# A change to a kernel

A Trainium2 kernel in raw Bass. Each change is traced through the code before it is run; then its result is given, and at the end why.

## The inputs

From the reference program:

~~~python
kernel_name = 'mk_early_fusion_d1_tok_img1024_r4_36e84a'
~~~

The reference program's inputs, by name, type and shape:

~~~text
x: float32 [16, 3, 128, 128]
txt: float32 [16, 128, 256]
L0_tok_W: float32 [256, 768]
L0_tok_b: float32 [256]
L0_attn_alpha: float32 []
L0_attn_Wq: float32 [256, 256]
L0_attn_bq: float32 [256]
L0_attn_Wk: float32 [256, 256]
L0_attn_bk: float32 [256]
L0_attn_Wv: float32 [256, 256]
L0_attn_bv: float32 [256]
L0_attn_W_o: float32 [16, 16, 16]
L0_attn_Wfc: float32 [256, 256]
L0_attn_bfc: float32 [256]
L0_ffn_W1: float32 [8, 256, 1024]
L0_ffn_b1: float32 [8, 1024]
L0_ffn_W2: float32 [8, 1024, 256]
L0_ffn_b2: float32 [8, 256]
L0_ffn_Wr: float32 [256, 8]
L0_ffn_br: float32 [8]
~~~

## The kernel

This version passes the check below. Parts that the changes do not touch are left out, as marked.

~~~python
from contextlib import ExitStack
import numpy as np
import concourse.bass as bass
from concourse import mybir
ALU = mybir.AluOpType
ACT = mybir.ActivationFunctionType
AXX = mybir.AxisListType.X
F32 = mybir.dt.float32
BF16 = mybir.dt.bfloat16
I32 = mybir.dt.int32
BATCH, IMG, TXT, D = 16, 64, 128, 256
SEQ = IMG + TXT
TOK = BATCH * SEQ
H, HD = 16, 16
PAIRS = H // 2
QUADS = H // 4
PD = 768
KD = PD // 128
E, FF = 8, 1024
FT = FF // 128
SLOT_TILES = TOK // 128 + E - 1
REGION = TOK
TABLE = (E - 1) * REGION + SLOT_TILES * 128
EARLY_BATCHES, EARLY_TILES = 12, 5
assert EARLY_BATCHES * SEQ > E * 127 + 128 * (EARLY_TILES - 1)
LATE_TILES = SLOT_TILES - EARLY_TILES
assert (LATE_TILES - 2) % 4 == 0
EPS = 1e-5
MAX_W, MIN_W = 120.0, 24.0
BIG = -1e30
C_EYE = 0
C_UPPER = C_EYE + 128
C_POS = C_UPPER + 128
C_PARITY = C_POS + 2
C_DESC = C_PARITY + 2
C_REGION = C_DESC + 8
C_TOK = C_REGION + 8
C_PART = C_TOK + 2
C_PAD = C_PART + 3
C_FIRST = C_PAD + 1
C_STEP = C_FIRST + 1
C_LE = C_STEP + 8 * 24
C_SLOT = C_LE + 64
C_ALL = C_SLOT + SLOT_TILES
F_IMG, F_XT, F_K, F_Q, F_V = "F_IMG", "F_XT", "F_K", "F_Q", "F_V"
B_TT, B_TI, B_OT, B_FC, B_XT, B_LG, B_RK = "B_TT", "B_TI", "B_OT", "B_FC", "B_XT", "B_LG", "B_RK"
SLOT_STEPS = {(0, 0): B_XT, (0, 1): B_LG, (0, 2): F_XT, (0, 3): F_Q, (1, 1): B_TT, (1, 2): B_RK, (1, 3): F_K,
              (2, 1): B_TI, (2, 2): B_OT, (2, 3): B_FC, (3, 1): F_IMG, (3, 2): F_V}
ORDER = [SLOT_STEPS[x] for x in sorted(SLOT_STEPS)]
SHIFT = {F_IMG: 2, F_XT: 1, F_K: 1, F_Q: 1, F_V: 1, B_TT: -1, B_TI: -1, B_OT: -1, B_FC: -1, B_XT: -2, B_LG: -2,
         B_RK: -2}
NEXT_IMG = "NEXT_IMG"
FIRST = [F_IMG, F_XT, F_Q, F_K, NEXT_IMG, F_V]
PATCH_PARTS = [0, 1, 3, KD]
def steps_of(b):
    return [x for x in ORDER if 0 <= b + SHIFT[x] < BATCH]
def constants():
    p = np.arange(128)
    c = np.zeros((128, C_ALL), np.float32)
    c[:, C_EYE:C_EYE + 128] = np.eye(128)
    c[:, C_UPPER:C_UPPER + 128] = p[:, None] < p[None, :]
    d = D // 2
    w = np.power(10000.0, 2.0 * np.arange(d) / d).astype(np.float32).astype(np.float64)
    pos = np.stack([np.sin(w), np.cos(w)], axis=1).reshape(-1).astype(np.float32)
    c[:, C_POS:C_POS + 2] = pos.reshape(2, 128).T
    c[:, C_PARITY] = p % 32 < 16
    c[:, C_PARITY + 1] = p % 32 >= 16
    c[:, C_DESC:C_DESC + 8] = 8 - np.arange(8)
    c[:, C_REGION:C_REGION + 8] = REGION * np.arange(8)
    c[:, C_TOK] = p + IMG - SEQ
    c[:, C_TOK + 1] = p - SEQ
    for k in range(3):
        c[:, C_PART + k] = p % 3 == k
    c[:, C_PAD] = TOK
    c[:, C_FIRST] = p == 0
    c[:, C_STEP:C_STEP + 192] = np.tile(128 * np.arange(24), 8)
    c[:, C_LE:C_LE + 64] = (np.arange(8)[None, :] <= np.arange(8)[:, None]).ravel()
    c[:, C_SLOT:C_SLOT + SLOT_TILES] = np.arange(SLOT_TILES)
    return c
def distances():
    p = np.arange(128)
    c = np.zeros((128, 640), np.float32)
    img, ta = np.arange(IMG), IMG + np.arange(64)
    txt = IMG + np.arange(TXT)
    keys_t = np.concatenate([txt, img, img, txt])
    keys_i = np.concatenate([ta, img, img, ta])
    c[:, 0:384] = 2 * abs((IMG + p)[:, None] - keys_t[None, :])
    c[:, 384:640] = 2 * abs((p % IMG)[:, None] - keys_i[None, :])
    return c
def selectors():
    s = np.zeros((128, E, 128), np.float32)
    for e in range(E):
        s[3 * e:3 * e + 3, e, :] = 1.0
    return s
def fusion_kernel(nc, patches, txt, txt_last, w_tok, b_tok, alpha, w_qkv, b_qk, b_v, wo_blocks, w_fc,
                  b_fc, w1, w2, b_rows, w_r, b_r, const, dist, sel, out):
    ctx = ExitStack()
    with ctx:
        def sb(name, shape, dt=F32):
            return ctx.enter_context(nc.sbuf_tensor(name, shape, dt))
        def sem(name):
            return ctx.enter_context(nc.semaphore(name))
        bank = [ctx.enter_context(nc.psum_tensor(f"bank{i}", [128, 512], F32)) for i in range(8)]
        rows_dram = nc.dram_tensor("rows_scratch", [TOK + 1, 2 * D], F32).ap()
        table_dram = nc.dram_tensor("slot_table", [TABLE, 2], I32).ap()
        w1_sb = sb("w1_sb", [128, E, 2, FF])
        w2_sb = sb("w2_sb", [128, E, FT, D])
# ... lines 108 to 119 left out
        NB = FF + D
# ... lines 121 to 140 left out
        def sbb(name, shape, dt=F32):
            return stage_b.enter_context(nc.sbuf_tensor(name, shape, dt))
        yT = sbb("yT", [128, 2, BATCH * IMG])
        wqkv_sb = sbb("wqkv_sb", [128, 2, 3 * D])
        kz = sbb("kz", [128, 2, 2, 384])
        qT = sbb("qT", [128, 2, 2, SEQ])
        xT = sbb("xT", [128, 2, SEQ])
        img_cols = sbb("img_cols", [128, 2, IMG])
        wf_sb = sbb("wf_sb", [128, 2, D])
        wr_sb = sbb("wr_sb", [128, 2, E])
        ones_f = sbb("ones_f", [128, 128])
        ones_b = sbb("ones_b", [128, 128], BF16)
# ... lines 153 to 205 left out
        rstd2 = sbb("rstd2", [128, 2])
        xfT = sbb("xfT", [128, 2, SEQ])
        r_lg = sbb("r_lg", [128, 2, E])
        r_mx = sbb("r_mx", [128, 2])
# ... lines 210 to 241 left out
        oT_ps = [bank[5], bank[6]]
        misc = bank[7]
        up_ps = [[bank[0], bank[1]], [bank[2], bank[3]]]
        hT_ps = [bank[4], bank[5]]
# ... lines 246 to 270 left out
        text_in = [sem(f"text_in{i}") for i in range(2)]
        misc_filled = sem("misc_filled")
        misc_drained = sem("misc_drained")
        ln1_stats = sem("ln1_stats")
        kz_ready = sem("kz_ready")
# ... lines 276 to 315 left out
        block = ctx.enter_context(nc.Block())
        def wait(eng, s, n):
            if not isinstance(n, int) or n > 0:
                eng.wait_ge(s, n)
        def wait_apart(eng, s, n):
            if not isinstance(n, int) or n > 0:
                eng.wait_ge(s, n)
                if not isinstance(n, int):
                    eng.sem_inc(apart_wait[eng.engine], 1)
        def misc_index(b, step):
            if not isinstance(b, int):
                return (b - 2) * len(ORDER) + (misc_index(2, ORDER[0]) + ORDER.index(step))
            if b < 0:
                return FIRST.index(step)
            return len(FIRST) + sum(len(steps_of(i)) for i in range(b)) + steps_of(b).index(step)
        class Chain:
            def __init__(self, eng, s, base=0):
                self.eng, self.s, self.base, self.n = eng, s, base, 0
            def __call__(self, ins, apart=False):
                self.n += 1
                ins.then_inc(self.s, 1)
                (wait_apart if apart else wait)(self.eng, self.s, self.base + self.n)
        def batches(eng, body):
            for b in range(2):
                body(b)
            with eng.Fori(1, BATCH // 2 - 1) as i:
                body(i * 2)
                body(i * 2 + 1, 1)
            for b in range(BATCH - 2, BATCH):
                body(b)
        def steps(b, q, place):
            step = SLOT_STEPS.get((q, place))
            return [step] if step and (not isinstance(b, int) or step in steps_of(b)) else []
        def par(b, odd):
            return b % 2 if isinstance(b, int) else odd
        @block.sync
        def _(sp):
# ... lines 353 to 355 left out
            sp.dma_start(cols[:, 2:6], b_qk).then_inc(small_in, 16)
            for c, (lo, hi) in enumerate(zip(PATCH_PARTS, PATCH_PARTS[1:])):
                k = slice(lo, hi)
                sp.dma_start(wtok_sb[:, k, :], w_tok[:, k, :]).then_inc(embed_in[c], 16)
                sp.dma_start(patch_sb[:, 0, k, :], patches[0][:, k, :]).then_inc(embed_in[c], 16)
# ... lines 361 to 374 left out
            sp.dma_start(br_bc[:, :], b_r.partition_broadcast(128)).then_inc(weights_in, 16)
            sp.dma_start(wr_sb[:, :, :], w_r).then_inc(weights_in, 16)
            sp.dma_start(dist_sb, dist).then_inc(weights_in, 16)
            sp.dma_start(sel_sb[:, :, :], sel).then_inc(experts_in, 16)
# ... lines 379 to 382 left out
            def place_v(b, p):
                sp.wait_ge(misc_drained, misc_index(b - 1, F_V) + 1)
                up = slice(H // 2, H)
                lo = slice(0, H // 2)
                sp.dma_start(vals[64:128, p, 1, :, :], vals[0:64, p, 0, :, :]).then_inc(v_placed, 16)
                sp.dma_start(vals[0:64, p, 2, :, :], vals[0:64, p, 0, :, :]).then_inc(v_placed, 16)
                sp.dma_start(vals[0:64, p, 1, up, :], vals[64:128, p, 2, up, :]).then_inc(v_placed, 16)
                sp.dma_start(vals[64:128, p, 2, lo, :], vals[0:64, p, 1, lo, :]).then_inc(v_placed, 16)
            def rows_to_dram(b):
                sp.wait_ge(xf_ready, b + 1)
                r = b * SEQ
                sp.dma_start(rows_dram[bass.ds(r, IMG), :], hx_i[:, :, :]).then_inc(rows_out, 16)
                sp.dma_start(rows_dram[bass.ds(r + IMG, TXT), :], hx_t[:, :, :]).then_inc(rows_out, 16)
            place_v(0, 0)
            sp.wait_ge(pads_out, 32)
# ... lines 398 to 400 left out
            def tile_meta(s, r):
                row = sp.value_load(tile_row[0:1, bass.ds(s, 1)], min_val=0, max_val=TABLE - 128)
                sp.dma_start(tmeta[:, r, :], table_dram[bass.ds(row, 128), :]).then_inc(tmeta_in[r], 16)
            def experts(e):
                sp.dma_start(w1_sb[:, bass.ds(e, 1), :, :], w1[:, bass.ds(e, 1), :, :]).then_inc(experts_in, 16)
                sp.dma_start(w2_sb[:, bass.ds(e, 1), :, :], w2[:, bass.ds(e, 1), :, :]).then_inc(experts_in, 16)
            def body(b, odd=0):
# ... lines 408 to 414 left out
                if p == 0:
                    experts(b // 2 if isinstance(b, int) else (b - odd) // 2)
                if not (isinstance(b, int) and b + 2 >= BATCH):
                    sp.wait_ge(xhat_ready, b + 1)
# ... lines 419 to 439 left out
                sp.wait_ge(scattered[r], 16 * ((SLOT_TILES - r + 1) // 2))
            sp.wait_ge(rows_out, 32 * BATCH)
            sp.wait_ge(v_placed, 64 * BATCH)
        @block.tensor
        def _(pe):
            mm = nc.tensor.matmul
            def embed(g, m, k):
                return mm(bank[2 * g + m][:, :], wtok_sb[:, k, 128 * m:128 * m + 128], patch_sb[:, g, k, :],
                          start=(k == 0), stop=(k == KD - 1))
            for k in range(KD):
                if k in PATCH_PARTS:
                    pe.wait_ge(embed_in[PATCH_PARTS.index(k)], 32)
                for m in range(2):
                    last = embed(0, m, k)
            last.then_inc(patch_done, 2)
            pe.wait_ge(set_dve, 1)
            mm(bank[4][:, 0:2], ones_f[0:BATCH, :], fluct[0:BATCH, :], start=True, stop=True)\
                .then_inc(set_pe, 1)
            def fill(b, step, body):
                n = misc_index(b, step)
                (wait_apart if step in (F_IMG, B_TI) else wait)(pe, misc_drained, n)
                body().then_inc(misc_filled, 1)
            def turn(dst, img, text):
                for k in range(2):
                    nc.tensor.transpose(dst[:, k, 64:SEQ], text[:, 128 * k:128 * k + 128], eye)
                    last = nc.tensor.transpose(dst[:, k, 0:64], img[:, 128 * k:128 * k + 128], eye[0:64, 0:64])
                return last
            mt3 = misc[:, 0:2 * SEQ].rearrange("p (k n) -> p k n", k=2)
            def front(bb, b, p, step):
                if step in (F_IMG, NEXT_IMG):
                    def f():
                        for k in range(2):
                            last = nc.tensor.transpose(misc[0:64, 128 * k:128 * k + 128],
                                                       img_cols[:, k, :], eye)
                        return last
                    pe.wait_ge(img_fetched, b + 1)
                if step == F_XT:
                    pe.wait_ge(xhat_ready, b + 1)
                    def f():
                        return turn(mt3, xhat_i[:, :], xhat_t[:, :])
                if step in (F_K, F_Q):
                    def f():
                        c = D if step == F_K else 0
                        for m in range(2):
                            for k in range(2):
                                last = mm(mt3[:, m, :], wqkv_sb[:, k, c + 128 * m:c + 128 * m + 128],
                                          xT[:, k, :], start=(k == 0), stop=(k == 1))
                        return last
                if step == F_V:
                    def f():
                        for k in range(2):
                            mm(misc[:, 0:D], xT[:, k, IMG:SEQ], wqkv_sb[:, k, 2 * D:3 * D], start=(k == 0),
                               stop=(k == 1))
                        for k in range(2):
                            for c in range(2):
                                last = mm(misc[64 * c:64 * c + 64, D:D + 128], xT[:, k, 0:IMG],
                                          wqkv_sb[:, k, 2 * D + 128 * c:2 * D + 128 * c + 128], start=(k == 0),
                                          stop=(k == 1))
                        return last
                fill(bb, step, f)
            def back(bb, b, step):
                if step == B_TT:
                    pe.wait_ge(o_copied, 2 * b + 2)
                if step in (B_TT, B_TI):
                    m, lo = (128, 0) if step == B_TT else (64, 128)
                    def f():
                        for c in range(4):
                            last = nc.tensor.transpose(misc[0:m, 128 * c:128 * c + 128], oT[:, c, lo:lo + m], eye)
                        return last
                if step == B_OT:
                    def f():
                        return turn(mt3, on_i[:, :], on_t[:, :])
                if step == B_FC:
                    def f():
                        for c, lo, m in ((0, IMG, 128), (1, 0, 64)):
                            for k in range(2):
                                last = mm(misc[0:m, D * c:D * c + D], onT[:, k, lo:lo + m], wf_sb[:, k, :],
                                          start=(k == 0), stop=(k == 1))
                        return last
                if step == B_XT:
                    pe.wait_ge(xf_ready, b + 1)
                    def f():
                        return turn(mt3, hx_i[:, 1, :], hx_t[:, 1, :])
                if step == B_LG:
                    def f():
                        for c, lo, m in ((0, IMG, 128), (1, 0, 64)):
                            for k in range(2):
                                last = mm(misc[0:m, E * c:E * c + E], xfT[:, k, lo:lo + m], wr_sb[:, k, :],
                                          start=(k == 0), stop=(k == 1))
                        return last
                if step == B_RK:
                    pe.wait_ge(onehot_ready, b + 1)
                    def f():
                        mm(misc[:, 0:E], upper_b[:, :], r_oh[:, 0, :], start=True, stop=False)
                        mm(misc[:, 0:E], ones_b[:, :], seen[:, :], start=False, stop=True)
                        mm(misc[0:64, E:2 * E], upper_b[0:64, 0:64], r_oh[0:64, 1, :], start=True, stop=False)
                        mm(misc[0:64, E:2 * E], ones_b[:, 0:64], r_oh[:, 0, :], start=False, stop=False)
                        last = mm(misc[0:64, E:2 * E], ones_b[:, 0:64], seen[:, :], start=False, stop=True)
                        if isinstance(b, int) and b == BATCH - 1:
                            cnt = misc[0:64, 2 * E:3 * E]
                            mm(cnt, ones_b[0:64, 0:64], r_oh[0:64, 1, :], start=True, stop=False)
                            mm(cnt, ones_b[:, 0:64], r_oh[:, 0, :], start=False, stop=False)
                            last = mm(cnt, ones_b[:, 0:64], seen[:, :], start=False, stop=True)
                        return last
                fill(bb, step, f)
            def scores(b, p, q, between):
                for j in range(2):
                    mm(s_t[j][:, 0:384], eye_b[:, :], mask_t[:, :], start=True, stop=False)
                between()
                if q == 0:
                    pe.wait_ge(kz_ready, b + 1)
                for j in range(2):
                    g = 2 * q + j
                    m, r = g // 4, 32 * (g % 4)
                    mm(s_t[j][:, 0:384], qT[r:r + 32, p, m, IMG:SEQ], kz[r:r + 32, p, m, :], start=False,
                       stop=True).then_inc(score_t, 1)
                if isinstance(b, int) and b == BATCH - 2 and q == 0:
                    pe.wait_ge(slots_ready, EARLY_BATCHES)
                    mm(s_i[:, 256:256 + E], ones_b[:, :], seen[:, :], start=True, stop=True)
                mm(s_i[:, 0:256], eye_b[:, :], mask_i[:, :], start=True, stop=False)
                for odd_head in range(2):
                    for j in range(2):
                        g = 2 * q + j
                        m, r, o = g // 4, 32 * (g % 4), slice(64 * j, 64 * j + 64)
                        if odd_head:
                            last = mm(s_i[o, 128:256], qT[r:r + 32, p, m, 0:IMG], kz[r:r + 32, p, m, 192:320],
                                      start=False, stop=True)
                        else:
                            ev = kz[r:r + 32, p, m, 0:256].rearrange("p (a n) -> p a n", a=2)[:, :, 0:64]
                            mm(s_i[o, 0:128].rearrange("p (a n) -> p a n", a=2), qT[r:r + 32, p, m, 0:IMG], ev,
                               start=False, stop=False)
                        if odd_head:
                            last.then_inc(score_i, 1)
            def turn_probs(b, q, between=None):
                k = b * QUADS + q
                for j in range(2):
                    if j == 1 and between:
                        between()
                    wait(pe, exp_t, 2 * k + j + 1)
                    wait(pe, (pt_copied, pt_copied2)[j], k)
                    for c in range(3):
                        nc.tensor.transpose(p_T[j][:, 128 * c:128 * c + 128], prob_t[:, j, 128 * c:128 * c + 128],
                                            eye)
                wait(pe, exp_i, k + 1)
                for c in range(2):
                    nc.tensor.transpose(p_T[c][:, 384:512], prob_i[:, 128 * c:128 * c + 128], eye)\
                        .then_inc(transposed, 1)
            def values(b, p, q):
                k = b * QUADS + q
                wait(pe, pt_copied, k + 1)
                wait(pe, pt_copied2, k + 1)
                if q == 0:
                    wait(pe, v_placed, (b + 1) * 64)
                if q % 2 == 0:
                    wait(pe, o_copied, 2 * b - 1 + q // 2)
                bk = oT_ps[q // 2]
                for i in range(2):
                    g = 2 * q + i
                    col = SEQ * (g // 2 % 2)
                    for j in range(2):
                        h = 2 * g + j
                        o = bk[32 * (h % 4):32 * (h % 4) + HD + 1, :]
                        mm(o[:, col:col + 128], vals[:, p, 0, h, :], probT[:, i, 256 * j:256 * j + 128],
                           start=True, stop=False)
                        s = slice(64 * j, 64 * j + 64)
                        mm(o[:, col:col + 128], vals[s, p, 1 + j, h, :], probT[s, i, 128:256], start=False,
                           stop=True)
                        last = mm(o[:, col + 128:col + SEQ], vals[:, p, 2 - j, h, :],
                                  probT[:, j, 384 + 64 * i:448 + 64 * i], start=True, stop=True)
                last.then_inc(pv_done, 1)
            before = {(0, 3): F_IMG, (1, 2): F_XT, (1, 3): F_Q, (1, 4): F_K, (1, 5): NEXT_IMG}
            pe.wait_ge(embed_in[-1], 16)
            for m in range(2):
                for k in range(KD):
                    if (m, k) in before:
                        step = before[m, k]
                        if step == F_Q:
                            pe.wait_ge(weights_in, 112)
                        front(-1, 1 if step == NEXT_IMG else 0, 0, step)
                    last = embed(1, m, k)
                last.then_inc(patch_done, 1)
            front(-1, 0, 0, F_V)
            pe.wait_ge(diag_in, 16 * H)
            pe.wait_ge(patch_evac, 1)
            for t in range(2):
                last = mm(bank[0][:, D * t:D * t + D], diag_sb[:, t, :], wfc_raw[:, t, :], start=True, stop=True)
            last.then_inc(set_pe, 1)
            pe.wait_ge(set_act, 3)
            pe.wait_ge(set_dve, 4)
            def turn_tokens(s, t):
                pe.wait_ge(gathered[t], (s - t) * 4 + 16)
                wait(pe, tok_copied, s)
                for k in range(2):
                    last = nc.tensor.transpose(tokT_ps[:, 128 * k:128 * k + 128],
                                               rows_sb[:, t, D + 128 * k:D + 128 * k + 128], eye)
                last.then_inc(tok_turned, 1)
            def body(b, odd=0):
                p = par(b, odd)
                def misc_steps(q, place):
                    for step in steps(b, q, place):
                        if step[0] == "F":
                            front(b, b + SHIFT[step], p if step == F_IMG else 1 - p, step)
                        else:
                            back(b, b + SHIFT[step], step)
                    if isinstance(b, int) and b == BATCH - 1 and q == QUADS - 1:
                        if place == 1:
                            pe.wait_ge(misc_drained, misc_index(b, B_FC) + 1)
                            turn_tokens(0, 0)
                        if place == 3:
                            turn_tokens(1, 1)
                first = isinstance(b, int) and b == 0
                for q in range(QUADS):
                    if q >= 1:
                        turn_probs(b, q - 1)
                    elif not first:
                        turn_probs(b - 1, QUADS - 1, lambda: misc_steps(q, 0))
                    scores(b, p, q, lambda: misc_steps(q, 1))
                    misc_steps(q, 2)
                    if q >= 1:
                        values(b, p, q - 1)
                    elif not first:
                        values(b - 1, 1 - p, QUADS - 1)
                    misc_steps(q, 3)
            batches(pe, body)
            def expert_of(s):
                return pe.value_load(tile_expert[0:1, bass.ds(s, 1)], min_val=0, max_val=E - 1)
            def up(s, r, n, e):
                if n == 0:
                    pe.wait_ge(tok_copied, s + 1)
                wait(pe, gelu_done, 2 * s - 3 + n)
                dst = up_ps[r][n][:, :]
                c = slice(512 * n, 512 * n + 512)
                mm(dst, sel_sb[:, bass.ds(e, 1), :].rearrange("p a n -> p (a n)"), bias_rows[:, c],
                   start=True, stop=False)
                for k in range(2):
                    last = mm(dst, tokT[:, r, k, :],
                              w1_sb[:, bass.ds(e, 1), k, c].rearrange("p a n -> p (a n)"),
                              start=False, stop=(k == 1))
                last.then_inc(up_done, 1)
            def turn_hidden(s, r, n):
                pe.wait_ge(gelu_done, 2 * s + n + 1)
                wait(pe, hid_copied, 2 * s - 1 + n)
                for k in range(4):
                    c = 512 * n + 128 * k
                    last = nc.tensor.transpose(hT_ps[n][:, 128 * k:128 * k + 128], hid[:, r, c:c + 128], eye)
                last.then_inc(hid_turned, 1)
            def down(s, r, e, between=None):
                wait(pe, y_ready, s)
                dst = down_ps[:, 0:D]
                mm(dst, sel_sb[:, bass.ds(e, 1), :].rearrange("p a n -> p (a n)"), bias_rows[:, FF:FF + D],
                   start=True, stop=False)
                for k in range(FT):
                    if k == FT // 2 and between:
                        between()
                    if k % 4 == 0:
                        pe.wait_ge(hid_copied, 2 * s + k // 4 + 1)
                    last = mm(dst, hidT[:, k, :], w2_sb[:, bass.ds(e, 1), k, :].rearrange("p a n -> p (a n)"),
                              start=False, stop=(k == FT - 1))
                last.then_inc(down_done, 1)
            def tile(s, t, e, more=True, ahead=True):
                r, after = t % 2, None
                if more:
                    after = expert_of(s + 1)
# ... lines 703 to 712 left out
            def chain(b, step):
                pe.wait_ge(tok_copied, turned)
                back(b, b + SHIFT[step], step)
            def turn_early(s, b, step):
                pe.wait_ge(misc_drained, misc_index(b, step) + 1)
                turn_tokens(s, s)
                return s + 1
            turn_probs(BATCH - 1, QUADS - 1, lambda: chain(BATCH, B_XT))
            pe.wait_ge(early_ready, 1)
            pe.wait_ge(experts_in, 32 * E + 16)
# ... lines 723 to 725 left out
            values(BATCH - 1, (BATCH - 1) % 2, QUADS - 1)
            chain(BATCH, B_LG)
            up(0, 0, 1, e)
            chain(BATCH, B_TT)
            up(1, 1, 0, after)
            chain(BATCH, B_RK)
            turn_hidden(0, 0, 0)
            chain(BATCH, B_TI)
# ... lines 734 to 740 left out
            up(2, 0, 0, after)
            chain(BATCH + 1, B_XT)
            turn_hidden(1, 1, 0)
            chain(BATCH + 1, B_LG)
            up(2, 0, 1, after)
            chain(BATCH + 1, B_RK)
            turn_hidden(1, 1, 1)
            turn_early(3, BATCH + 1, B_RK)
            down(1, 1, e)
            e = after
# ... lines 751 to 762 left out
        def _(act):
# ... lines 764 to 767 left out
            def embed_out(n):
                act.wait_ge(patch_done, n + 1)
                a_(yT[:, n % 2, 512 * (n // 2):512 * (n // 2) + 512], bank[n][:, :], ACT.Identity,
                   bias=pos_b[:, n % 2:n % 2 + 1]).then_inc(patch_evac, 1)
            embed_out(0)
            embed_out(1)
            def exps_text(b, q, j):
                k = b * QUADS + q
                act.wait_ge(max_t, 2 * k + j + 1)
                for i in range(2):
                    c = slice(192 * i, 192 * i + 192)
                    last = a_(prob_t[:, j, c], s_t[j][:, c], ACT.Exp, bias=nmax_t[:, j, i:i + 1])
                last.then_inc(exp_t, 1)
            def exps_image(b, q):
                k = b * QUADS + q
                act.wait_ge(max_i, k + 1)
                for i in range(2):
                    c = slice(128 * i, 128 * i + 128)
                    last = a_(prob_i[:, c], s_i[:, c], ACT.Exp, bias=nmax_i[:, i:i + 1])
                last.then_inc(exp_i, 1)
            mt3 = misc[:, 0:2 * SEQ].rearrange("p (k n) -> p k n", k=2)
            def copy_probs2(b, q):
                k = b * QUADS + q
                wait(act, pv_done, k)
                act.wait_ge(transposed, 2 * k + 2)
                a_(probT[:, 1, :], p_T[1][:, :], ACT.Copy).then_inc(pt_copied2, 1)
            def copy_out(b, n):
                act.wait_ge(pv_done, b * QUADS + 2 * n + 2)
                if n == 0 and not (isinstance(b, int) and b == 0):
                    act.wait_ge(misc_filled, misc_index(b, B_TI) + 1)
                a_(oT[:, 2 * n:2 * n + 2, :], oT_ps[n][:, 0:2 * SEQ].rearrange("p (k n) -> p k n", k=2),
                   ACT.Copy).then_inc(o_copied, 1)
            def drain(bb, b, p, step):
                act.wait_ge(misc_filled, misc_index(bb, step) + 1)
                if step in (F_IMG, NEXT_IMG):
                    wait(act, hb_ready, b - 1)
                    last = a_(h_i[:, p, :], misc[0:64, 0:D], ACT.Copy)
                if step == F_XT:
                    last = a_(xT[:, :, :], mt3, ACT.Copy)
                if step == B_OT:
                    last = a_(onT[:, :, :], mt3, ACT.Copy)
                if step == B_XT:
                    last = a_(xfT[:, :, :], mt3, ACT.Copy)
                if step == F_K:
                    wait(act, kz_ready, b)
                    last = a_(k_raw[:, :, :], mt3, ACT.Copy)
                last.then_inc(misc_drained, 1)
            act.wait_ge(set_dve, 3)
            a_(tmp_c, signal, ACT.Exp, scale=-1.0).then_inc(set_act, 1)
            drain(-1, 0, 0, F_IMG)
            embed_out(2)
            for step in (F_XT, F_K):
                drain(-1, 0, 0, step)
            drain(-1, 1, 1, NEXT_IMG)
# ... lines 822 to 824 left out
            def router_exp(b):
                act.wait_ge(diff_ready, b + 1)
                a_(r_ex[:, :, :], r_d[:, :, :], ACT.Exp).then_inc(exp_ready, 1)
            def body(b, odd=0):
                p = par(b, odd)
                def drains(q, place):
                    for step in steps(b, q, place):
                        if step in (F_XT, F_K, F_IMG, B_OT, B_XT):
                            drain(b, b + SHIFT[step], p if step == F_IMG else 1 - p, step)
                for q in range(QUADS):
                    drains(q, 0)
                    if q >= 1:
                        copy_probs2(b, q - 1)
                    elif not (isinstance(b, int) and b == 0):
                        copy_probs2(b - 1, QUADS - 1)
                    drains(q, 1)
# ... lines 841 to 855 left out
            def gelu(s, r, n):
                act.wait_ge(up_done, 2 * s + n + 1)
                wait(act, hid_turned, 2 * s - 3 + n)
                a_(hid[:, r, 512 * n:512 * n + 512], up_ps[r][n][:, :], ACT.Gelu).then_inc(gelu_done, 1)
            drain(BATCH, BATCH - 2, 0, B_XT)
            copy_probs2(BATCH - 1, QUADS - 1)
            copy_out(BATCH - 1, 1)
# ... lines 863 to 867 left out
            gelu(1, 1, 1)
            drain(BATCH + 1, BATCH - 1, 0, B_XT)
            gelu(2, 0, 0)
            router_exp(BATCH - 1)
# ... lines 872 to 881 left out
        def _(dve):
# ... lines 883 to 927 left out
            for n in range(2):
                link(v.memset(oT_ps[n][:, :], 0.0))
            mt3 = misc[:, 0:2 * SEQ].rearrange("p (k n) -> p k n", k=2)
            def ln1(b, p, drained):
                dve.wait_ge(text_in[p], (b - p) * 8 + 16)
                dve.wait_ge(misc_drained, drained)
                fl = Chain(dve, fchain, b)
                v.bn_stats(stats1[:, 0, :], h_t[:, p, :])
                fl(v.bn_stats(stats1[0:64, 1, :], h_i[:, p, :]), apart=True)
                v.bn_aggr(mv1[:, 0, :], stats1[:, 0, :])
                v.bn_aggr(mv1[0:64, 1, :], stats1[0:64, 1, :]).then_inc(ln1_stats, 1)
            def normalise(b, p):
                dve.wait_ge(rstd1_ready, b + 1)
                v.tensor_scalar(xhat_t[:, :], h_t[:, p, :], mv1[:, 0, 0:1], rstd1[:, 0:1], ALU.subtract,
                                ALU.mult)
                v.tensor_scalar(xhat_i[:, :], h_i[:, p, :], mv1[0:64, 1, 0:1], rstd1[0:64, 1:2], ALU.subtract,
                                ALU.mult).then_inc(xhat_ready, 1)
            def normalise_new(b):
                dve.wait_ge(rstd2_ready, b + 1)
                v.tensor_scalar(hx_t[:, 1, :], hx_t[:, 0, :], mv2[:, 0, 0:1], rstd2[:, 0:1], ALU.subtract,
                                ALU.mult)
                v.tensor_scalar(hx_i[:, 1, :], hx_i[:, 0, :], mv2[0:64, 1, 0:1], rstd2[0:64, 1:2],
                                ALU.subtract, ALU.mult).then_inc(xf_ready, 1)
            def q_out(bb, p):
                dve.wait_ge(misc_filled, misc_index(bb, F_Q) + 1)
                v.scalar_tensor_tensor(qT[:, p, :, :], mt3, 0.25,
                                       bq4.rearrange("p (m n) -> p m n", n=1).broadcast_to([128, 2, SEQ]),
                                       ALU.mult, ALU.add).then_inc(misc_drained, 1)
            def k_out(bb, p):
                dve.wait_ge(misc_drained, misc_index(bb, F_K) + 1)
                even, odd = cst[:, C_PARITY:C_PARITY + 1], cst[:, C_PARITY + 1:C_PARITY + 2]
                def bias(b, n):
                    return b.rearrange("p (m n) -> p m n", n=1).broadcast_to([128, 2, n])
                for lo, n, frm, par_, b in ((0, 128, IMG, even, bk_even), (128, 64, 0, even, bk_even),
                                            (192, SEQ, 0, odd, bk_odd)):
                    last = v.scalar_tensor_tensor(kz[:, p, :, lo:lo + n], k_raw[:, :, frm:frm + n], par_,
                                                  bias(b, n), ALU.mult, ALU.add)
                last.then_inc(kz_ready, 1)
            def v_out(bb, p):
                dve.wait_ge(misc_filled, misc_index(bb, F_V) + 1)
                for rows, tile_, heads, ps in ((slice(0, 64), 1, slice(0, H // 2), misc[0:64, D:D + 128]),
                                               (slice(64, 128), 2, slice(H // 2, H), misc[64:128, D:D + 128]),
                                               (slice(0, 128), 0, slice(0, H), misc[:, 0:D])):
                    last = v.tensor_tensor(vals[rows, p, tile_, heads, 0:HD], ps.rearrange("p (h d) -> p h d", d=HD),
                                           bv_bc[rows, HD * heads.start:HD * heads.stop]
                                           .rearrange("p (h d) -> p h d", d=HD), ALU.add)
                last.then_inc(misc_drained, 1)
            def maxes_text(b, q, j):
                dve.wait_ge(score_t, (b * QUADS + q) * 2 + j + 1)
                v.tensor_reduce(nmax_t[:, j, :], s_t[j][:, 0:384].rearrange("p (a n) -> p a n", a=2),
                                AXX, ALU.max, negate=True).then_inc(max_t, 1)
            def maxes_image(b, q):
                dve.wait_ge(score_i, (b * QUADS + q) * 2 + 2)
                v.tensor_reduce(nmax_i[:, :], s_i[:, 0:256].rearrange("p (a n) -> p a n", a=2),
                                AXX, ALU.max, negate=True).then_inc(max_i, 1)
            def copy_probs(b, q):
                k = b * QUADS + q
                wait(dve, pv_done, k)
                dve.wait_ge(transposed, 2 * k + 1)
                v.tensor_copy(probT[:, 0, :], p_T[0][:, :]).then_inc(pt_copied, 1)
            def norm_out(bb, b, step):
                dve.wait_ge(misc_filled, misc_index(bb, step) + 1)
                m, rinv, on = (128, rinv_t, on_t) if step == B_TT else (64, rinv_i, on_i)
                ps = misc[0:m, :].rearrange("p (h d) -> p h d", h=H)
                oc = Chain(dve, ochain, b * 2 + (step == B_TI))
                oc(v.reciprocal(rinv[:, :], ps[:, :, HD]))
                v.tensor_tensor(on[:, :].rearrange("p (h d) -> p h d", h=H), ps[:, :, 0:HD],
                                rinv[:, :].rearrange("p (h d) -> p h d", d=1).broadcast_to([m, H, HD]),
                                ALU.mult).then_inc(misc_drained, 1)
            def residual(bb, b, p):
                dve.wait_ge(misc_filled, misc_index(bb, B_FC) + 1)
                dve.wait_ge(hb_ready, b + 1)
                wait(dve, rows_out, b * 32)
                v.tensor_tensor(hx_t[:, 0, :], misc[:, 0:D], hb_t[:, p, :], ALU.add)
                v.tensor_tensor(hx_i[:, 0, :], misc[0:64, D:2 * D], hb_i[:, p, :], ALU.add)\
                    .then_inc(misc_drained, 1)
            def ln2(bb, b):
                lc = Chain(dve, lchain, b)
                dve.wait_ge(misc_drained, misc_index(bb, B_FC) + 1)
                v.bn_stats(stats2[:, 0, :], hx_t[:, 0, :])
                lc(v.bn_stats(stats2[0:64, 1, :], hx_i[:, 0, :]), apart=True)
                v.bn_aggr(mv2[:, 0, :], stats2[:, 0, :])
                v.bn_aggr(mv2[0:64, 1, :], stats2[0:64, 1, :]).then_inc(ln2_stats, 1)
            ROUTE = 7
            def bc(ap):
                return ap.rearrange("p (a e) -> p a e", e=1).broadcast_to([128, 2, E])
            def bc2(ap):
                return ap.rearrange("p (a e) -> p a e", a=1).broadcast_to([128, 2, E])
            def take_logits(bb, b):
                dve.wait_ge(misc_filled, misc_index(bb, B_LG) + 1)
                v.tensor_tensor(r_lg[:, :, :], misc[:, 0:2 * E].rearrange("p (a e) -> p a e", a=2),
                                bc2(br_bc[:, :]), ALU.add).then_inc(misc_drained, 1)
            def route(bb, b):
                dve.wait_ge(misc_drained, misc_index(bb, B_LG) + 1)
                rc = Chain(dve, rchain, b * ROUTE)
                rc(v.tensor_reduce(r_mx[:, :], r_lg[:, :, :], AXX, ALU.max))
                v.tensor_tensor(r_d[:, :, :], r_lg[:, :, :], bc(r_mx[:, :]), ALU.subtract)\
                    .then_inc(diff_ready, 1)
                rc(v.tensor_tensor(r_eq[:, :, :], r_lg[:, :, :], bc(r_mx[:, :]), ALU.is_equal))
                rc(v.tensor_tensor(r_sc[:, :, :], r_eq[:, :, :], bc2(cst[:, C_DESC:C_DESC + E]), ALU.mult))
                rc(v.tensor_reduce(r_ix[:, :], r_sc[:, :, :], AXX, ALU.max))
                v.tensor_tensor(r_oh[:, :, :], bc2(cst[:, C_DESC:C_DESC + E]), bc(r_ix[:, :]), ALU.is_equal)\
                    .then_inc(onehot_ready, 1)
            def take_ranks(bb, b):
                dve.wait_ge(misc_filled, misc_index(bb, B_RK) + 1)
                if isinstance(b, int) and b == BATCH - 1:
                    link(v.tensor_copy(t_num[:, :], misc[0:1, 2 * E:3 * E]))
                v.tensor_tensor(r_pos[:, :, :], misc[:, 0:2 * E].rearrange("p (a e) -> p a e", a=2),
                                bc2(cst[:, C_REGION:C_REGION + E]), ALU.add).then_inc(misc_drained, 1)
            def place_tokens(bb, b):
                wait(dve, table_out, b * 32)
                rc = Chain(dve, rchain, b * ROUTE + 4)
                v.tensor_scalar(tok_f[:, :], tok_f[:, :], float(SEQ), None, ALU.add)
                v.tensor_tensor(seen[:, :], seen[:, :], r_oh[:, 0, :], ALU.add)
                dve.wait_ge(exp_ready, b + 1)
                rc(v.tensor_reduce(r_sum[:, :], r_ex[:, :, :], AXX, ALU.add))
                dve.wait_ge(misc_drained, misc_index(bb, B_RK) + 1)
                v.tensor_tensor(r_sel[:, :, :], r_pos[:, :, :], r_oh[:, :, :], ALU.mult)
                v.tensor_copy(meta[:, :, 0], tok_f[:, :])
# ... lines 1047 to 1068 left out
            k_out(-1, 0)
            ln1(1, 1, misc_index(-1, NEXT_IMG) + 1)
            v_out(-1, 0)
            def tokens(s, r):
                dve.wait_ge(tok_turned, s + 1)
                wait(dve, up_done, 2 * s - 2)
                v.tensor_copy(tokT[:, r, :, :], tokT_ps[:, 0:256].rearrange("p (k n) -> p k n", k=2))\
                    .then_inc(tok_copied, 1)
            slot_no = cst[0:1, C_SLOT:C_SLOT + LATE_TILES]
            def count_tiles():
                link(v.tensor_tensor(t_cmp[:, :, 0:24],
                                     t_num[:, :].rearrange("p (e a) -> p e a", a=1).broadcast_to([1, E, 24]),
                                     cst[0:1, C_STEP:C_STEP + 192].rearrange("p (e a) -> p e a", e=E), ALU.is_gt))
                link(v.tensor_reduce(t_num[:, :], t_cmp[:, :, 0:24], AXX, ALU.add))
                link(v.tensor_tensor(t_cmp[:, :, 0:E],
                                     t_num[:, :].rearrange("p (a e) -> p a e", a=1).broadcast_to([1, E, E]),
                                     cst[0:1, C_LE:C_LE + 64].rearrange("p (e a) -> p e a", e=E), ALU.mult))
                link(v.tensor_reduce(t_cum[:, :], t_cmp[:, :, 0:E], AXX, ALU.add))
# ... lines 1087 to 1104 left out
            def early_counts():
                dve.wait_ge(table_out, 32 * EARLY_BATCHES)
                dve.wait_ge(hb_ready, BATCH - 1)
                count_tiles()
            def early_table():
                write_tiles(EARLY_TILES, E * 24, 0, 0.0, early_ready)
                link(v.tensor_scalar(early_cum[:, :], t_cum[:, :], float(EARLY_TILES), None, ALU.min))
                v.tensor_copy(early_num[:, 0:1], early_cum[:, 0:1])
                link(v.tensor_tensor(early_num[:, 1:E], early_cum[:, 1:E], early_cum[:, 0:E - 1], ALU.subtract))
            def late_table():
                dve.wait_ge(hb_ready, BATCH)
                count_tiles()
                v.tensor_tensor(t_cum[:, :], t_cum[:, :], early_cum[:, :], ALU.subtract)
                link(v.tensor_tensor(t_num[:, 0:E - 1], t_num[:, 0:E - 1], early_num[:, 1:E], ALU.subtract))
                write_tiles(LATE_TILES, E * 24, EARLY_TILES, early_num[:, 0:1], tiles_ready)
            def body(b, odd=0):
# ... lines 1121 to 1123 left out
                def drains(q, place):
                    for step in steps(b, q, place):
                        if step in (B_TT, B_TI):
                            norm_out(b, b - 1, step)
                        if step == B_FC:
                            residual(b, b - 1, 1 - p)
                        if step == F_Q:
                            q_out(b, 1 - p)
                        if step == F_V:
                            v_out(b, 1 - p)
                        if step == B_LG:
                            take_logits(b, b - 2)
                        if step == B_RK:
                            take_ranks(b, b - 2)
                late = not (isinstance(b, int) and b < 2)
                early = isinstance(b, int) and b == BATCH - 2
                for q in range(QUADS):
                    if q >= 1:
                        copy_probs(b, q - 1)
                    elif not first:
                        copy_probs(b - 1, QUADS - 1)
                    if q == 3 and not first:
# ... lines 1146 to 1173 left out
                    if q == 3 and not (isinstance(b, int) and b + 2 >= BATCH):
                        ln1(b + 2, p, misc_index(b, F_IMG) + 1)
                    drains(q, 3)
            batches(dve, body)
            tokens(1, 1)
            copy_probs(BATCH - 1, QUADS - 1)
            def hidden(s, n):
                dve.wait_ge(hid_turned, 2 * s + n + 1)
                wait(dve, down_done, s)
                v.tensor_copy(hidT[:, 4 * n:4 * n + 4, :], hT_ps[n][:, :].rearrange("p (k n) -> p k n", k=4))\
                    .then_inc(hid_copied, 1)
            def result(s, r, q, u):
                dve.wait_ge(down_done, s + 1)
                wait(dve, scattered[r], (s - r) * 8)
                v.scalar_tensor_tensor(y_sb[:, r, :], down_ps[:, 0:D], tmeta[:, u, 1:2].bitcast(F32),
                                       rows_sb[:, q, 0:D], ALU.mult, ALU.add).then_inc(y_ready, 1)
            def tile(s, r, q, u, ahead=True):
                hidden(s, 0)
                hidden(s, 1)
                if ahead:
                    tokens(s + 2, r)
                result(s, r, q, u)
            take_logits(BATCH, BATCH - 2)
            route(BATCH, BATCH - 2)
            norm_out(BATCH, BATCH - 1, B_TT)
            take_ranks(BATCH, BATCH - 2)
            hidden(0, 0)
# ... lines 1201 to 1224 left out
        def _(pool):
# ... lines 1226 to 1239 left out
            def fetch_image(b):
                q.tensor_copy(img_cols[:, :, :], yT[:, :, bass.ds(b * IMG, IMG)]).then_inc(img_fetched, 1)
            def rstd(b, dst, mv, stats, chain, ready):
                wait_apart(pool, stats, b + 1)
                c = Chain(pool, chain, b)
                c(q.tensor_scalar(dst[:, :], mv[:, :, 1], EPS, None, ALU.add))
                q.tensor_tensor(dst[:, :], dst[:, :], neg_half[:, :], ALU.pow).then_inc(ready, 1)
            def rstd_first(b):
                rstd(b, rstd1, mv1, ln1_stats, pchain, rstd1_ready)
            def rstd_new(b):
                rstd(b, rstd2, mv2, ln2_stats, pchain2, rstd2_ready)
            def add_bias(b, p):
                wait(pool, ln2_stats, b - 1)
                q.tensor_tensor(hb_t[:, p, :], h_t[:, p, :], bfc_bc[:, :], ALU.add)
                q.tensor_tensor(hb_i[:, p, :], h_i[:, p, :], bfc_bc[0:64, :], ALU.add).then_inc(hb_ready, 1)
            def enter(b):
                wait_apart(pool, slots_ready, b + 1)
                for c, m in ((0, 128), (1, 64)):
                    q.indirect_dma_start(table_dram, bass.IndirectOffsetOnAxis(ap=slot_i[0:m, c:c + 1], axis=0),
                                         meta[0:m, c, :], None).then_inc(table_out, 16)
            def gather(s, t, u):
                wait_apart(pool, tmeta_in[u], (s - u) * 2 + 16)
                early = isinstance(s, int) and s < EARLY_TILES
                q.indirect_dma_start(rows_sb[:, t, :], None, rows_dram[0:EARLY_BATCHES * SEQ, :] if early else rows_dram,
                                     bass.IndirectOffsetOnAxis(ap=tmeta[:, u, 0:1], axis=0))\
                    .then_inc(gathered[t], 16)
# ... lines 1266 to 1292 left out
            def scatter(s, r, u):
                wait_apart(pool, y_ready, s + 1)
                q.indirect_dma_start(out, bass.IndirectOffsetOnAxis(ap=tmeta[:, u, 0:1], axis=0),
                                     y_sb[:, r, :], None, bounds_check=TOK - 1, oob_is_err=False)\
                    .then_inc(scattered[r], 16)
            def tile(s, c, ahead=True):
                scatter(s, c % 2, c)
                if ahead:
                    gather(s + 4, c % 4, (c + 4) % 8)
# ... lines 1302 to 1316 left out
_INS = ["patches", "txt", "txt_last", "w_tok", "b_tok", "alpha", "w_qkv", "b_qk", "b_v", "wo_blocks", "w_fc",
        "b_fc", "w1", "w2", "b_rows", "w_r", "b_r", "const", "dist", "sel"]
def kernel(x, txt, L0_tok_W, L0_tok_b, L0_attn_alpha, L0_attn_Wq, L0_attn_bq, L0_attn_Wk, L0_attn_bk,
# ... lines 1320 to 1325 left out
    A = np.asarray
    def rows(w):
        w = A(w)
        return w.reshape(-1, 128, w.shape[-1]).transpose(1, 0, 2)
    def columns(*vs):
        return np.concatenate([A(v).reshape(2, 128).T for v in vs], axis=1)
# ... lines 1332 to 1356 left out
    for name in _INS:
        a = np.ascontiguousarray(arrays[name])
        feeds[f"in_{name}"] = a
        args.append(nc.dram_tensor(f"in_{name}", a.shape, _mybir.dt.from_np(a.dtype), kind="ExternalInput").ap())
    args.append(nc.dram_tensor("out_0", (TOK, D), _mybir.dt.from_np(np.dtype("float32")),
# ... lines 1362 to 1366 left out
~~~

## The check

Each version is built for the chip and then run in the instruction-level simulator with its race detector on. The run must end, and the outputs must be finite and agree with the reference within bounds. A version can fail by a data race, a semaphore race, a deadlock, NaN or inf, wrong values, a read of memory that it has not written, or a refusal by the build. The simulator fills memory that was never written with NaN and refuses most reads of bytes that still belong to an earlier tile.

## Change 1, to the kernel above

~~~diff
--- before.py
+++ after.py
@@ -44,7 +44,7 @@
 C_ALL = C_SLOT + SLOT_TILES
 F_IMG, F_XT, F_K, F_Q, F_V = "F_IMG", "F_XT", "F_K", "F_Q", "F_V"
 B_TT, B_TI, B_OT, B_FC, B_XT, B_LG, B_RK = "B_TT", "B_TI", "B_OT", "B_FC", "B_XT", "B_LG", "B_RK"
-SLOT_STEPS = {(0, 0): B_XT, (0, 1): B_LG, (0, 2): F_XT, (0, 3): F_Q, (1, 1): B_TT, (1, 2): B_RK, (1, 3): F_K,
+SLOT_STEPS = {(0, 0): B_XT, (0, 2): B_LG, (0, 3): F_XT, (1, 1): B_TT, (1, 2): B_RK, (1, 3): F_K, (1, 0): F_Q,
               (2, 1): B_TI, (2, 2): B_OT, (2, 3): B_FC, (3, 1): F_IMG, (3, 2): F_V}
 ORDER = [SLOT_STEPS[x] for x in sorted(SLOT_STEPS)]
 SHIFT = {F_IMG: 2, F_XT: 1, F_K: 1, F_Q: 1, F_V: 1, B_TT: -1, B_TI: -1, B_OT: -1, B_FC: -1, B_XT: -2, B_LG: -2,
~~~

### Trace

1. The only hunk rewrites the first line of `SLOT_STEPS`. B_LG moves from (0,1) to (0,2), F_XT from (0,2) to (0,3), and F_Q from (0,3) to (1,0). Everything else stays, (1,1) B_TT, (1,2) B_RK and (1,3) F_K among it. What this touches is the issue places of fills and drains of `misc` (bank 7), the semaphores `misc_filled` and `misc_drained`, and through them xfT, xT, qT and r_lg. No shape, allocation or operand changes.

2. Does the numbering change? `ORDER` takes the sorted keys: (0,0) B_XT, (0,2) B_LG, (0,3) F_XT, (1,0) F_Q, (1,1) B_TT, (1,2) B_RK, (1,3) F_K, (2,1) B_TI, (2,2) B_OT, (2,3) B_FC, (3,1) F_IMG, (3,2) F_V. The old sorted keys give the same sequence. `misc_index` therefore returns the same numbers as before, and it still counts F_Q in every batch where `0 <= b + 1 < BATCH`. The numbering itself is sound.

3. Is a missing key (0,1) harmful? `steps` uses `SLOT_STEPS.get((q, place))` and returns an empty list for None. The `between()` call in `scores` at q=0 then emits no step, which is legal.

4. Which places does the PE visit? In its `body` each q runs this:
   - q=0, not first: `turn_probs(b - 1, QUADS - 1, lambda: misc_steps(q, 0))`
   - q>=1: `turn_probs(b, q - 1)`, with no `between`
   - every q: `scores(b, p, q, lambda: misc_steps(q, 1))`, `misc_steps(q, 2)`, `misc_steps(q, 3)`

   Place 0 is visited only when q is 0. The pair (1,0) is never passed to `misc_steps`, so `front(..., F_Q)` is not issued in any batch body, the Fori bodies included. The preamble's F_Q, issued by `front(-1, ...)` from the `before` table, is untouched.

5. Could another PE line issue the batch F_Q? The tail's printed calls of `chain` name only B steps. F_Q is needed from batch 0 on, and `body(0)` is printed whole for this engine, so nothing inside it fills the gap.

6. Counts for b=0. `len(FIRST)` is 6. `steps_of(0)` keeps the steps with SHIFT >= 0: F_XT, F_Q, F_K, F_IMG, F_V. Their indices are 6, 7, 8, 9 and 10.
   - After the preamble the PE has made 6 fills and the drains can reach 6.
   - q=0, place 3: F_XT waits `misc_drained >= 6`, fills, and `misc_filled` becomes 7. ACT's `drain` for F_XT waits `misc_filled >= 7` and raises `misc_drained` to 7.
   - q=1, place 0: nothing on the PE.
   - q=1, place 3: F_K runs `fill`, which waits `misc_drained >= misc_index(0, F_K)` = 8.

7. Who could raise `misc_drained` from 7 to 8? The candidates are the following.
   - DVE `q_out(0, 1)` waits `misc_filled >= misc_index(0, F_Q) + 1` = 8, while `misc_filled` stands at 7. The eighth fill would be F_K, which the PE is holding.
   - ACT's drain of F_K waits `misc_filled >= 9`.
   - Drains of F_IMG and F_V wait for 10 and 11.

   Whether the partly hidden DVE body calls `drains(1, 0)` makes no difference. If it does, `q_out` waits on a fill that never comes. If it does not, no F_Q drain exists at all. `misc_drained` stays at 7 either way.

8. Is there an earlier stop or an earlier different fault? F_XT now comes after `misc_steps(0, 2)`, and waits `xhat_ready >= 2`, produced by DVE `normalise(1, ...)`, whose place in the body is left out. A stop there would be the same class of failure. The `misc` bank stays guarded, since `fill` waits for the previous drain and `drain` waits for its own fill. The write of xT by ACT waits for the F_XT fill. That fill follows the preamble's F_V matmuls on the PE, which read xT, and MATMULs complete in program order according to the Trainium skill's "TensorE: Matmul & The Clock Gate" page. No race shows before the stall.

9. What does the stall hold back? The PE queue stops before F_K of batch 0, so `values(0, 0, 0)` has been issued but the q=2 scores never come. DVE and ACT then wait for scores and fills, and SP's `place_v` waits for an F_V drain. Nothing can break the circle.

10. The move of B_LG to (0,2) matters only from b=2. Its fill would wait for the B_XT drain through `misc_index`, which orders the xfT write before the matmul's read. That closes, but the run does not get so far.

11. Forecast: the dropped F_Q fill is certain on every schedule and is met in batch 0 at q=1, where the PE waits for `misc_drained` 8 while it can reach only 7. The expected result is a hang.

Verdict before the run: it deadlocks (chance of passing: 2 in 100).

### Result

The version deadlocked.

~~~text
DeadlockException: Deadlock detected!
simulate(): machine quiescent with 37 timeline(s) still parked — deadlock:
  core 0 I-110: parked on SemWait { wait: SyncWait { sync_type: semaphore, id: 131, ant_name: Some("misc_drained"), wait_mode: sem_ge_imm, wait_value: Some(11), wait_reg: None }, receive_overhead_ns: 0 }
  core 0 I-3519: parked on SemWait { wait: SyncWait { sync_type: semaphore, id: 130, ant_name: Some("misc_filled"), wait_mode: sem_ge_imm, wait_value: Some(9), wait_reg: None }, receive_overhead_ns: 4 }
  core 0 I-4209: parked on SemWait { wait: SyncWait { sync_type: semaphore, id: 143, ant_name: Some("transposed"), wait_mode: sem_ge_imm, wait_value: Some(3), wait_reg: None }, receive_overhead_ns: 7 }
  core 0 I-5367: parked on SemWait { wait: SyncWait { sync_type: semaphore, id: 132, ant_name: Some("ln1_stats"), wait_mode: sem_ge_imm, wait_value: Some(3), wait_reg: None }, receive_overhead_ns: 35 }
[cut]
~~~

## Trying a fix

Steps 4 and 7 found it: key (1, 0) is never passed to `misc_steps`, so fill 8 is missing, and the printed `misc_filled` 9 and `misc_drained` 11 cannot come. The message is cut. F_Q needs a place that PE and DVE both visit, before B_TT.

~~~diff
--- before.py
+++ after.py
@@ -45,5 +45,5 @@
 F_IMG, F_XT, F_K, F_Q, F_V = "F_IMG", "F_XT", "F_K", "F_Q", "F_V"
 B_TT, B_TI, B_OT, B_FC, B_XT, B_LG, B_RK = "B_TT", "B_TI", "B_OT", "B_FC", "B_XT", "B_LG", "B_RK"
-SLOT_STEPS = {(0, 0): B_XT, (0, 2): B_LG, (0, 3): F_XT, (1, 1): B_TT, (1, 2): B_RK, (1, 3): F_K, (1, 0): F_Q,
+SLOT_STEPS = {(0, 0): B_XT, (0, 2): B_LG, (0, 3): F_XT, (1, 1): F_Q, (1, 1, 1): B_TT, (1, 2): B_RK, (1, 3): F_K,
               (2, 1): B_TI, (2, 2): B_OT, (2, 3): B_FC, (3, 1): F_IMG, (3, 2): F_V}
 ORDER = [SLOT_STEPS[x] for x in sorted(SLOT_STEPS)]
@@ -345,6 +345,6 @@
                 body(b)
         def steps(b, q, place):
-            step = SLOT_STEPS.get((q, place))
-            return [step] if step and (not isinstance(b, int) or step in steps_of(b)) else []
+            found = [SLOT_STEPS[x] for x in sorted(SLOT_STEPS) if x[:2] == (q, place)]
+            return [x for x in found if not isinstance(b, int) or x in steps_of(b)]
         def par(b, odd):
             return b % 2 if isinstance(b, int) else odd
~~~

Place (1, 1) now yields F_Q and then B_TT on PE and DVE alike; the sorted keys keep `ORDER`, so every index stands. In batch 0 the F_Q fill gives `misc_filled` 8, `q_out` gives `misc_drained` 8, and F_K follows. The main risk is B_LG at (0, 2): the left-out DVE call of `route` may come before `drains(0, 2)` and wait for a drain behind it, from batch 2 on. Chance of passing: 62 in 100.

The patched version passed the check.

The run confirms that a visited place for F_Q ends the stall, and that the late B_LG and F_XT are sound in the simulator; it was not run on a chip. The patch cures the fault and gives up only place (1, 0). The forecast's doubt over `route` was a guess at left-out lines, and the pass removes it. "before B_TT" keeps `ORDER`, but the printed lines do not show it to be a need.

## Why change 1 failed

The rule comes from the code: every step that `misc_index` counts must be filled and drained, since each `fill` waits for all the drains numbered before it. Before the change `(0, 3): F_Q` kept it, because `misc_steps(q, 3)` on the PE and `drains(q, 3)` on the vector engine run for each q in every batch body.

The code's waits are unsatisfiable on a chip too, and the Trainium skill's "Debugging Trainium Hangs" page names such waits as a cause of hangs. The failing version was not run on a chip.

The trace in hindsight. The forecast was right. Step 4 decided it and steps 6 and 7 gave the count. Step 9 is partly false: "DVE and ACT then wait for scores and fills". The vector engine waits for `transposed` 3, which comes from `turn_probs(0, 1)` before the q=2 scores; ACT does wait for a fill, `misc_filled` 9.

Step 7 left open whether the vector engine calls `drains(1, 0)`. Its park at `transposed` 3, past q=1, shows that it did not stop in `q_out`. Step 8's doubt over `xhat_ready` 2 closes as well: ACT stands at the F_K drain, so the F_XT fill before it took place. Both steps had named left-out lines. Step 10's view that B_LG at (0, 2) closes is borne out by the patched version, which keeps it there and passes.

To carry over. When a change moves a step to another key of a schedule table, check that each engine that must issue or drain the step really visits that (q, place), since the numbering still counts a step that nobody issues.
